# A change to a kernel

A Trainium2 kernel in raw Bass. Each change is traced through the code before it is run; then its result is given, and at the end why.

## The inputs

From the reference program:

~~~python
kernel_name = 'mk_decoder_preln_d1_seqx_r4_4030d6'
~~~

The reference program's inputs, by name, type and shape:

~~~text
x: float32 [8, 512, 256]
ctx_1024: float32 [8, 64, 256]
L0_attn_W_in: float32 [1024, 256]
L0_attn_conv_w: float32 [512, 1, 4]
L0_attn_conv_b: float32 [512]
L0_attn_W_x: float32 [96, 512]
L0_attn_W_dt: float32 [512, 64]
L0_attn_b_dt: float32 [512]
L0_attn_A_log: float32 [512, 16]
L0_attn_D_skip: float32 [512]
L0_attn_W_out: float32 [256, 512]
L0_xattn_Wq: float32 [256, 256]
L0_xattn_bq: float32 [256]
L0_xattn_Wk: float32 [256, 256]
L0_xattn_bk: float32 [256]
L0_xattn_Wv: float32 [256, 256]
L0_xattn_bv: float32 [256]
L0_xattn_Wo: float32 [256, 256]
L0_xattn_bo: float32 [256]
L0_ffn_Wfc_s: float32 [256, 1024]
L0_ffn_bfc_s: float32 [1024]
L0_ffn_Wproj_s: float32 [1024, 256]
L0_ffn_bproj_s: float32 [256]
L0_ffn_Wr: float32 [256, 8]
L0_ffn_Wfc: float32 [8, 256, 1024]
L0_ffn_bfc: float32 [8, 1024]
L0_ffn_Wproj: float32 [8, 1024, 256]
L0_ffn_bproj: float32 [8, 256]
~~~

## The kernel

This version passes the check below. Parts that the changes do not touch are left out, as marked.

~~~python
def build(nc, d):
    import concourse.bass as bass
    from concourse import mybir
    from contextlib import ExitStack
    BF16 = mybir.dt.bfloat16
    F32, F32R, I32 = mybir.dt.float32, mybir.dt.float32r, mybir.dt.int32
    ALU = mybir.AluOpType
    ACT = mybir.ActivationFunctionType
    AX = mybir.AxisListType.X
    P = 128
    B, L, D = d["x"].shape
    N = B * L
    TILES, TB = N // P, L // P
    KD = D // P
    S = d["ctxT"].shape[2] // B
    EI, NS = d["W_outT"].shape[0], 16
    KE = EI // P
    R = d["W_dtT"].shape[0]
    H = 16
    DK = D // H
    HH = H // KD
    NP = H // 2
    PW = 2 * DK
    E = d["Wfc"].shape[0]
# ... lines 25 to 30 stand in the diff
    GATE, TOK = D, D + E
    SCALE = DK ** -0.5
    BIG = 1e30
    out = d["out"]
    ctx = ExitStack()
    with ctx:
        class Place:
            def __init__(self, at):
                self.at = at
            def __call__(self, name, shape, dt=F32):
                held = 4
                for n in shape[1:]:
                    held *= n
                t = nc.alloc_sbuf_tensor_at(name, list(shape), dt, offset=self.at)
                self.at += -(-held // 64) * 64
                return t
        sb = Place(-(-nc.sbuf_base // 64) * 64)
        X = sb("X", [P, TILES, D])
        ident = sb("ident", [P, P])
# ... lines 50 to 63 left out
        PS = ctx.enter_context(nc.psum_tensor("PS", [P, 8, 512], F32))
        RG = nc.dram_tensor("routed_rows", [E * ROOM, ROW], F32, kind="Internal").ap()
        def phase_sems(c, names):
            return [c.enter_context(nc.semaphore(n)) for n in names.split()]
# ... lines 68 to 71 left out
        def pool_wait(pool, sem, value):
            pool.wait_ge(sem, value)
            pool.sem_inc(pool_waits, 1)
        def norm_stats(link, tiles):
# ... lines 76 to 78 left out
            nc.vector.sem_inc(bn_waits, 1)
# ... lines 80 to 82 left out
        def norm_rstd(pool, done, before):
            nc.gpsimd.tensor_tensor(vare[:], mv[:, :, 1], eps4, ALU.add).then_inc(done, 1)
            pool_wait(pool, done, before + 1)
# ... lines 86 to 96 left out
        def low(eng, out, whole, high):
            return eng.tensor_tensor(out, whole, high.bitcast(F32), ALU.subtract)
# ... lines 99 to 105 left out
        prior = sb.at
        fcraw = sb("fcraw", [P, KD, HID])
        prraw = sb("prraw", [P, KH, D])
        wfs = [sb("wfs" + n, [P, KD, HID], F32R) for n in "hl"]
        wps = [sb("wps" + n, [P, KH, D], F32R) for n in "hl"]
        slot_bytes = 4 * KE * L
        sz = Place(prior)("sz", [P, SLOTS, KE * L])
        ab = Place(max(sb.at, prior + 4 * B * KE * L))
# ... lines 114 to 117 left out
        hT_at = ab.at
# ... lines 119 to 123 left out
        ctx2_at = ab.at
# ... lines 125 to 128 left out
        bfc_at = ab.at
        ab.at += 256
        win_at = ab.at
        kbd_at = win_at + 4 * 2 * KD * EI
        split_at = kbd_at + 4 * B * KD * HG * S
        def first_stage():
            hT = Place(hT_at)("hT", [P, 2, KD, L])
            winp = [Place(win_at + 4 * i * KD * EI)("win" + n, [P, KD, EI], F32R) for i, n in enumerate("hl")]
            kbd = Place(kbd_at)("kbd", [P, B, KD, HG * S])
            cU = Place(kbd_at)("cU", [P, G, NA * NE])
            tmp = Place(split_at)
            wouts = [tmp("wout" + n, [P, KE, D], F32R) for n in "hl"]
            hTl = tmp("hTl", [P, 2, KD, L], F32R)
            gh1_at = tmp.at
            tmp.at += slot_bytes
            gh = [Place(prior + (SLOTS + i) * slot_bytes)("gh%d" % (i // 2), [P, KE * L], F32R) for i in (0, 2)]
            ksb = Place(gh1_at)("ksb", [P, 2, NA, P])
# ... lines 146 to 148 left out
            powers = Place(prior + 3 * slot_bytes)("powers", [P, G, NB + NA])
            gl = Place(prior)("gl", [P, SLOTS, KE * L], F32R)
            tmp = Place(prior + (SLOTS + 1) * slot_bytes)
# ... lines 152 to 167 left out
            x_in = phase_sems(ctx, " ".join("x_in_%d" % b for b in range(B)))
            hn_ready = phase_sems(ctx, "hn_ready_by_dve hn_ready_by_pool")
            (consts_in, w_in, win_in, kv_in, wout_in, late_in, small_mm, ones_ready, alog_ready, alog_exp, dlt_ready,
# ... lines 171 to 173 left out
             k_ready, bv_ready, bo_psum, bo_ready) = phase_sems(ctx, """consts_in w_in win_in kv_in wout_in late_in
# ... lines 175 to 182 left out
            def first_sync(sp, small_loads, up_load, down_load):
                def x_load(b):
                    sp.dma_start(X[:, b * TB:(b + 1) * TB, :],
                                 d["x"][b].rearrange("(t p) d -> p t d", p=P)).then_inc(x_in[b], 16)
                x_load(0)
                for dst, src in ((ident[:], d["ident"]), (small[:], d["small"])):
# ... lines 189 to 218 left out
            def first_tensor(pe, first_rows, first_queries, first_scores, second_rows):
# ... lines 220 to 224 left out
                def transposes(b):
                    for half in hn_ready:
                        pe.wait_ge(half, b + 1)
                    if b:
                        rows_split(b - 1)
                    for t in range(TB):
                        for k in range(KD):
                            last = nc.tensor.transpose(PS[:, 4 + k, t * P:(t + 1) * P],
                                                       hn[:, t, k * P:(k + 1) * P], ident[:])
                    last.then_inc(hT_psum, 1)
# ... lines 235 to 266 left out
                def kernel_turn(half):
# ... lines 268 to 273 left out
                    for a in range(NA):
                        for j in range(2):
                            rows = slice(NB * j, NB * (j + 1))
                            last = nc.tensor.transpose(PS[:, bank + j, a * NB:(a + 1) * NB], ksb[rows, half, a, :],
                                                       ident[rows, rows])
# ... lines 279 to 295 left out
                def out_part(b, part=range(TB)):
# ... lines 297 to 299 left out
                    for t in part:
                        if b and t % 2 == 0:
                            pe.wait_ge(x1_ready, 2 * (b - 1) + t // 2 + 1)
                        for e in range(KE):
                            at = e * L + t * P
                            last = product(PS[:, 6 + t // 2, (t % 2) * D:(t % 2 + 1) * D],
                                           (gh[b % 2][:, at:at + P], gl[:, b % SLOTS, at:at + P]),
# ... lines 307 to 331 left out
                for i, src in enumerate((rate, coef)):
                    last = nc.tensor.transpose(PS[:, 7, P + G * i:P + G * (i + 1)], src[:], ident[0:G, 0:G])
# ... lines 334 to 354 left out
                first_rows()
# ... lines 356 to 369 left out
            def first_vector(dve, first_rows, first_queries, second_rows, first_maxima, last_maxima):
# ... lines 371 to 377 left out
                def stats_part(b):
                    dve.wait_ge(x_in[b], 16)
# ... lines 380 to 388 left out
                def x_low(b):
                    if b >= 2:
                        dve.wait_ge(z_psum, KE * (b - 1))
                    for k in range(KD):
                        dve.wait_ge(hT_high, KD * b + k + 1)
                        low(nc.vector, hTl[:, b % 2, k, :], PS[:, 4 + k, :], hTh[:, b % 2, k, :]).then_inc(hT_low, 1)
# ... lines 395 to 426 left out
                def gate_low(b):
                    dve.wait_ge(g_high, b + 1)
                    low(nc.vector, gl[:, b % SLOTS, :], sz[:, b % SLOTS, :], gh[b % 2][:]).then_inc(g_low, 1)
# ... lines 430 to 478 left out
                low(nc.vector, winp[1][:], win[:], winp[0][:]).then_inc(win_split, 1)
# ... lines 480 to 496 left out
                low(nc.vector, wouts[1][:], wout[:], wouts[0][:]).then_inc(wout_split, 1)
# ... lines 498 to 522 left out
                first_rows()
# ... lines 524 to 528 left out
                nc.vector.tensor_copy(ident16[:], ident[:])
# ... lines 530 to 542 left out
            def first_scalar(act, first_rows, first_queries):
# ... lines 544 to 635 left out
                first_rows()
# ... lines 637 to 639 left out
            def first_gpsimd(pool):
                nc.gpsimd.memset(vbd[:], 0.0).then_inc(vz, 1)
                nc.gpsimd.memset(onesbd[:], 0.0).then_inc(vz, 1)
                pool_wait(pool, vz, 2)
                for m in range(KD):
                    for h in range(2):
                        nc.gpsimd.memset(onesbd[h * S:(h + 1) * S, m, 2 * m + h:2 * m + h + 1], 1.0).then_inc(vz, 1)
                        pool_wait(pool, vz, 3 + 2 * m + h)
                pool_wait(pool, consts_in, 32)
# ... lines 649 to 654 left out
                for b in range(B):
                    pool_wait(pool, hn_var, b + 1)
                    norm_rstd(pool, hn_rstd, 2 * b)
                    pool_wait(pool, hn_rstd, 2 * b + 2)
                    if b:
                        pool_wait(pool, hT_psum, b)
                    norm_apply(b, nc.gpsimd, range(BY_DVE[b], TB)).then_inc(hn_ready[1], 1)
                    if b == 5:
                        pool_wait(pool, raw_psum, 2)
                        pool_wait(pool, kT_ready, KD)
# ... lines 665 to 669 left out
                pool_wait(pool, k_ready, KD * B)
                pool_wait(pool, hn_var, B + 1)
# ... lines 672 to 675 left out
        def attention_stage():
            tmp = Place(kbd_at + 4 * B * KD * HG * S)
            gap = Place(sb.at)
            old = Place(win_at)
            NG = P // 32
# ... lines 681 to 691 left out
            used = Place(ctx2_at)
# ... lines 693 to 695 left out
            bps_at = used.at
            causalT = tmp("causalT", [P, S])
            causalT16 = tmp("causalT16", [P, S], BF16)
            late_at = tmp.at
            hTp_at = Place(hT_at)
            hTp = [hTp_at("hTb" + n, [P, KD, L], F32R) for n in "hl"]
            lowrow = small[:, 20:21]
            (hn_var, hn_rstd, hn_ready, hT_psum, hT_ready, q_psum, qT_ready, bo_added, n_psum, n_max, mx_twice,
             mxT_psum, mx_high, mx_ready, s_psum, p_ready, o_psum, o_divided, oT_high, oT_ready, y_psum, x2_ready,
             s_chain, ws_in, ws_high, ws_low, hT_high, w_high, w_split, t_in, consts_ready,
             mx_zeroed, den_psum, den_ready, dT_psum, rec_ready, r_psum, o_copied, recs_ready) = phase_sems(
# ... lines 707 to 728 left out
            def attention_tensor(pe):
                def transpose_x(b, i):
# ... lines 731 to 738 left out
                    for t in pair(i):
                        for k in range(KD):
                            last = nc.tensor.transpose(PS[:, x_bank(b, i), (k * 2 + t % 2) * P:(k * 2 + t % 2 + 1) * P],
                                                       hn[:, t, k * P:(k + 1) * P], ident[:])
# ... lines 743 to 755 left out
                def row_scores(b, t):
# ... lines 757 to 762 left out
                    for m in range(KD):
                        for half in range(2):
                            rows = slice(half * P // 2, (half + 1) * P // 2)
                            at = PS[:, 4 + half, :].rearrange("p (i m n) -> p i m n", i=2, m=KD)[:, :, m, :]
                            last = nc.tensor.matmul(
                                at, qT[rows, b % 2, m, t * P:(t + 1) * P],
# ... lines 769 to 776 left out
                def transpose_maxima(b):
# ... lines 778 to 782 left out
                    for t in range(TB):
                        last = nc.tensor.transpose(PS[:, MB, t * P:(t + 1) * P], mxpad[:, t, :], ident[:])
# ... lines 785 to 804 left out
                def weigh_values(b):
# ... lines 806 to 811 left out
                    for m in range(KD):
                        for j in range(NG):
                            at = (m * NG + j) * PW
                            last = nc.tensor.matmul(PS[32 * j:32 * j + 32, m, :], vbd[:, b, at:at + PW],
                                                    prT[:, m, j, :], start=True, stop=True, skip_group_check=True)
                    last.then_inc(o_psum, 1)
                def transpose_sums(b):
                    pe.wait_ge(den_ready, b + 1)
                    for t in range(TB):
                        last = nc.tensor.transpose(PS[:, 3, t * P:(t + 1) * P], denT[:, t * P:(t + 1) * P], ident[:])
                    last.then_inc(dT_psum, 1)
                def spread_inverse(b):
                    for m in range(KD):
                        pe.wait_ge(recs_ready, KD * b + m + 1)
                        for t in range(TB):
                            last = nc.tensor.transpose(PS[:, 2 + m, t * P:(t + 1) * P], recs[:, m, t, :], ident[:])
                    last.then_inc(r_psum, 1)
                def project_o(b, i, tiles=None, bank=YB):
# ... lines 830 to 834 left out
                    for t in tiles or pair(i):
# ... lines 836 to 839 left out
                        if t % 2:
                            last.then_inc(y_psum, 1)
                def first_rows():
                    for i in range(2):
                        transpose_x(0, i)
# ... lines 845 to 848 left out
                first[1](pe, first_rows, first_queries, lambda t: row_scores(0, t), lambda i: transpose_x(1, i))
# ... lines 850 to 881 left out
            def attention_scalar(act):
# ... lines 883 to 912 left out
                def o_high(b, m):
                    act.wait_ge(o_divided, b + 1)
                    if b:
                        act.wait_ge(y_psum, 2 * b)
                    nc.scalar.activation(oTp[0][:, m, :], oT[:, m, :], ACT.Copy).then_inc(oT_high, 1)
                def first_rows():
                    nc.scalar.activation(wqp[0][:], wq[:], ACT.Copy).then_inc(w_high, 1)
                    for i in range(2):
                        x_high(0, i)
# ... lines 922 to 925 left out
                first[2](act, first_rows, first_queries)
# ... lines 927 to 957 left out
            def attention_gpsimd(pool):
                def rstds(i):
                    pool_wait(pool, hn_var, i + 1)
                    norm_rstd(pool, hn_rstd, 2 * i)
                def add_bo(b):
                    pool_wait(pool, hn_ready, TB * b + TB)
# ... lines 964 to 967 left out
                pool.sem_inc(hn_rstd, 2)
                rstds(1)
                nc.gpsimd.memset(mxpad[:], 0.0).then_inc(mx_zeroed, 1)
                pool_wait(pool, bo_ready, 1)
# ... lines 972 to 977 left out
            def attention_vector(dve):
# ... lines 979 to 992 left out
                def x_low(b, i):
                    dve.wait_ge(hT_high, 2 * b + i + 1)
                    cols = slice(2 * i * P, 2 * (i + 1) * P)
                    low(nc.vector, hTp[1][:, :, cols], PS[:, x_bank(b, i), :].rearrange("p (k n) -> p k n", k=KD),
# ... lines 997 to 1020 left out
                def o_low(b, m):
                    dve.wait_ge(oT_high, KD * b + m + 1)
                    low(nc.vector, oTp[1][:, m, :], oT[:, m, :], oTp[0][:, m, :]).then_inc(oT_ready, 1)
                def residual(b, i, bank=YB):
                    dve.wait_ge(bo_added, TB * b + 2 * i + 2)
                    dve.wait_ge(y_psum, 2 * b + i + 1)
                    xs = X[:, TB * b + 2 * i:TB * b + 2 * i + 2, :].rearrange("p t d -> p (t d)")
                    nc.vector.tensor_tensor(xs, xs, PS[:, bank, :], ALU.add).then_inc(x2_ready, 1)
                def first_rows():
                    norm_apply(0).then_inc(hn_ready, TB)
                def first_queries():
                    dve.wait_ge(w_high, 1)
                    low(nc.vector, wqp[1][:], wq[:], wqp[0][:]).then_inc(w_split, 1)
# ... lines 1034 to 1036 left out
                def second_rows():
# ... lines 1038 to 1043 left out
                    low(nc.vector, wop[1][:], wo[:], wop[0][:]).then_inc(w_split, 1)
# ... lines 1045 to 1054 left out
                dve.sem_inc(hn_var, 1)
                first[4](dve, first_rows, first_queries, second_rows, first_maxima, last_maxima)
# ... lines 1057 to 1060 left out
                for b in range(B - 1):
# ... lines 1062 to 1088 left out
                    if 0 < b < 5:
# ... lines 1090 to 1092 left out
                        low(nc.vector, parts[1][:, part], whole[:, part], parts[0][:, part]).then_inc(ws_low, 1)
# ... lines 1094 to 1100 left out
        with ExitStack() as c:
            tmp = Place(sb.at)
            wfc = [tmp("wfc" + n, [P, 2, KD, HID], F32R) for n in "hl"]
            wpr = [tmp("wpr" + n, [P, 2, KH, D], F32R) for n in "hl"]
            odd_at = tmp.at - 4 * KH * D
            even_at = tmp.at - 2 * 4 * 2 * KH * D - 4 * KD * HID
            bfc = Place(bfc_at)("bfc", [P, E, KH])
            early = Place(win_at)
            carry = early("carry", [P, E])
            (w_in, hn_var, hn_rstd, hn_ready, hT_psum, hT_ready, h_psum, h_ready, y_psum, x3_ready,
             l_psum, l_read, chosen, r_psum, r_read, gates_exp, slots_ready, rows_ready, hn_copied, scattered,
             bias_added, carry_ready, pads_stored, stored, s_chain, pads_zeroed, wr_split, hT_high,
             l_ready, raw_in, e_high, e_low, lT_psum, lT_ready, ends_ready, wr_in) = phase_sems(
                ctx, """c_w_in c_hn_var c_hn_rstd c_hn_ready c_hT_psum c_hT_ready c_h_psum c_h_ready c_y_psum
                c_x3_ready c_l_psum c_l_read c_chosen c_r_psum c_r_read c_gates_exp c_slots_ready c_rows_ready
                c_hn_copied c_scattered c_bias_added c_carry_ready c_pads_stored c_stored c_chain
                c_pads_zeroed c_wr_split c_hT_high c_l_ready c_raw_in c_e_high c_e_low c_lT_psum c_lT_ready
                c_ends_ready c_wr_in""")
            HELD = 4
            tbl = early("tbl", [P, 2 * E], I32)
            def load_weights(pool, e):
                pool.dma_start(fcraw[:], d["Wfc"][bass.ds(e, 1)].rearrange("a (k p) n -> p (a k) n",
                                                                           p=P)).then_inc(raw_in, 16)
                pool.dma_start(prraw[:], d["Wproj"][bass.ds(e, 1)].rearrange("a (k p) n -> p (a k) n",
                                                                             p=P)).then_inc(raw_in, 16)
            def split_high(par):
                for k in range(KD):
                    nc.scalar.activation(wfc[0][:, par, k], fcraw[:, k], ACT.Copy).then_inc(e_high, 1)
                for k in range(KD):
# ... lines 1130 to 1138 stand in the diff
            tok = early("tok", [P, TB])
            lg = early("lg", [P, 8, TB, E])
            oh = early("oh", [P, 2, TB, E])
            both = early("both", [P, TB, E], BF16)
            triones = early("triones", [P, 2, P], BF16)
            m4 = early("m4", [P, 8, TB])
            meta = early("meta", [P, TB, ROW - D])
            slot = early("slot", [P, TB, 2], I32)
            slotc = early("slotc", [P, TB, 2], I32)
            ends = early("ends", [P, E], I32)
            cnt = early("cnt", [P, 4, E])
            xT_even, xT_odd = Place(even_at), Place(odd_at)
            xTs = [[xT_even("xT0" + n, [P, KD, L], F32R) for n in "hl"], [xT_odd("xT1" + n, [P, KD, L], F32R) for n in "hl"]]
            bps = Place(bps_at)("bps", [P, D])
            tm = Place(kbd_at)
# ... lines 1154 to 1159 stand in the diff
            lT = late("lT", [E, L])
            cmp_ = Place(tm.at)("cmp", [P, E, NBR - 1])
            W_IN = 16 * 3
            def shared_sync(sp):
                sp.wait_ge(att_s_psum, 2 * NG * (B - 1))
                sp.dma_start(wr[:], d["Wr"].rearrange("(k p) e -> p k e", p=P)).then_inc(wr_in, 16)
                for dst, src in ((bfs[:], d["bfc_s"]), (bps[:], d["bproj_s"].to_broadcast([P, D])),
                                 (bfc[:], d["bfc"])):
                    sp.dma_start(dst, src).then_inc(w_in, 16)
                ov = out.rearrange("(t p) d -> p t d", p=P)
                def store(b):
                    sp.wait_ge(x3_ready, TB * b + 2 * TB)
                    sp.dma_start(ov[:, TB * b:TB * b + TB, :], X[:, TB * b:TB * b + TB, :]).then_inc(stored, 16)
                for b in range(B - 2):
                    store(b)
                sp.wait_ge(pads_zeroed, 1)
                sp.dma_start(out[N:N + BLK, :].rearrange("(h p) d -> p h d", p=P),
                             pads[:, :, 0:D]).then_inc(stored, 16)
                sp.wait_ge(ends_ready, 1)
                ends_of = [sp.value_load(ends[0:1, e:e + 1], min_val=e * ROOM, max_val=e * ROOM + N)
                           for e in range(E)]
                for end in ends_of:
                    sp.dma_start(RG[bass.ds(end, BLK), :].rearrange("(h p) c -> p h c", p=P),
# ... lines 1183 to 1192 stand in the diff
                        pe.wait_ge(lT_ready, b)
                        pe.wait_ge(r_read, b)
                    for t in range(TB):
                        for k in range(KD):
                            last = nc.tensor.transpose(PS[:, 4 + k, t * P:(t + 1) * P],
                                                       hn[:, t, k * P:(k + 1) * P], ident[:])
                    last.then_inc(hT_psum, 1)
                def up(b, js):
                    for j in js:
                        pe.wait_ge(h_ready, KH * b + j + 1)
                        js = slice(j * P, (j + 1) * P)
                        for k in range(KD):
                            last = product(PS[:, j % 4, :], [w[:, k, js] for w in wfs],
                                           [x[:, k, :] for x in xTs[b % 2]], k == 0, k == KD - 1)
                        last.then_inc(h_psum, 1)
# ... lines 1208 to 1213 left out
                def transpose_logits(b):
                    pe.wait_ge(lT_ready, b + 1)
                    pe.sem_inc(pe_waits, 1)
                    for t in range(TB):
                        last = nc.tensor.transpose(PS[:, 5, t * E:(t + 1) * E], lT[0:E, t * P:(t + 1) * P],
                                                   ident[0:E, 0:E])
# ... lines 1220 to 1231 left out
                def down(b, tiles):
                    for t in tiles:
                        if t % 2 == 0:
                            pe.wait_ge(x3_ready, TB * b + t + 2)
                        for j in range(KH):
                            if t == 0:
                                pe.wait_ge(l_ready, KH * b + j + 1 + 2)
                            last = product(PS[:, 6 + t // 2, (t % 2) * D:(t % 2 + 1) * D],
                                           [h[:, j, t * P:(t + 1) * P] for h in hid],
                                           [w[:, j, :] for w in wps], j == 0, j == KH - 1)
                        if t % 2:
                            last.then_inc(y_psum, 1)
                def whole(b, first=2):
                    if b < B - 1:
                        transposes(b + 1)
                    up(b, range(first, 5))
                    if b < B - 1:
                        logits(b + 1)
                    up(b, range(5, KH))
                    if b < B - 1:
                        transpose_logits(b + 1)
                    down(b, range(2))
# ... lines 1254 to 1261 stand in the diff
                key_scores, project_o, weigh_values, transpose_sums, spread_inverse = attention[1](pe)
                key_scores(B - 1, 0)
                transposes(0)
                project_o(B - 2, 0)
                key_scores(B - 1, 1)
                pe.wait_ge(wr_split, 2)
                logits(0)
                weigh_values(B - 1)
                transpose_sums(B - 1)
                project_o(B - 2, 1)
                transpose_logits(0)
                spread_inverse(B - 1)
                pe.wait_ge(att_ws_low, TB)
                pe.wait_ge(att_o_copied, B)
# ... lines 1276 to 1295 left out
            def shared_scalar(act):
# ... lines 1297 to 1300 left out
                def gelus(b, js):
                    for j in js:
                        act.wait_ge(h_psum, KH * b + j + 1)
                        nc.scalar.activation(hid[0][:, j, :], PS[:, j % 4, :], ACT.Gelu_apprx_tanh,
                                             bias=bfs[:, j:j + 1])
                        act.wait_ge(l_ready, KH * b + j + 1)
                        nc.scalar.activation(act32[:, j % 2, :], PS[:, j % 4, :], ACT.Gelu_apprx_tanh,
                                             bias=bfs[:, j:j + 1]).then_inc(h_ready, 1)
# ... lines 1309 to 1332 left out
                act.sem_inc(h_ready, HELD)
# ... lines 1334 to 1356 left out
            def shared_gpsimd(pool):
                def rstds(b):
                    pool_wait(pool, hn_var, b + 1)
                    norm_rstd(pool, hn_rstd, 2 * b)
                def add_bias(b):
                    pool_wait(pool, hn_ready, b + 1)
# ... lines 1363 to 1365 left out
                def send_rows(b):
                    pool_wait(pool, slots_ready, b + 1)
                    nc.gpsimd.tensor_copy(rows[:, :, D:ROW], meta[:]).then_inc(rows_ready, 1)
                    nc.gpsimd.tensor_copy(slotc[:], slot[:]).then_inc(rows_ready, 1)
                    pool_wait(pool, rows_ready, 2 * b + 4)
                    pool_wait(pool, hn_copied, b + 1)
                    for t in range(TB):
                        for m in range(2):
                            nc.gpsimd.indirect_dma_start(
                                out=RG, out_offset=bass.IndirectOffsetOnAxis(ap=slotc[:, t, m:m + 1], axis=0),
                                in_=rows[:, t, :], in_offset=None).then_inc(scattered, 16)
                attention[3](pool)
                pool_wait(pool, w_in, W_IN)
                pool_wait(pool, att_ws_low, TB)
                load_weights(pool, 0)
                pool_wait(pool, att_s_psum, 2 * NG * B)
                nc.gpsimd.memset(pads[:], 0.0).then_inc(pads_zeroed, 1)
                pool.sem_inc(rows_ready, 2)
                pool.sem_inc(hn_rstd, 2)
                add_bias(0)
                rstds(1)
                add_bias(1)
                for b in range(B):
                    send_rows(b)
                    if b < B - 2:
# ... lines 1391 to 1397 stand in the diff
                n = [0]
                def link(ins):
                    n[0] += 1
                    ins.then_inc(s_chain, 1)
                    dve.wait_ge(s_chain, n[0])
                def tiles(b):
                    return [X[:, TB * b + t, :] for t in range(TB)]
                def stats_part(b):
                    norm_stats(link, tiles(b)).then_inc(hn_var, 1)
                def apply_part(b):
                    if not isinstance(b, int) or b:
                        dve.wait_ge(hT_psum, b)
                        dve.wait_ge(hn_copied, b)
# ... lines 1411 to 1434 left out
                def lows(b, js):
                    for j in js:
                        dve.wait_ge(h_ready, KH * b + j + 1 + HELD)
                        low(nc.vector, hid[1][:, j, :], act32[:, j % 2, :], hid[0][:, j, :]).then_inc(l_ready, 1)
                def x_low(b):
                    for k in range(KD):
                        dve.wait_ge(hT_high, KD * b + k + 1)
                        low(nc.vector, xTs[b % 2][1][:, k, :], PS[:, 4 + k, :],
# ... lines 1443 to 1457 left out
                def place_gates(b):
# ... lines 1459 to 1464 left out
                    link(nc.vector.tensor_tensor(meta[:, :, 0:E], lg[:, 4, :, :], lg[:, 5, :, :], ALU.add))
                    nc.vector.tensor_copy(meta[:, :, E], tok[:]).then_inc(slots_ready, 1)
                    dve.wait_ge(slots_ready, b + 1)
                    link(nc.vector.tensor_scalar(tok[:], tok[:], float(L), None, ALU.add))
                def residual(b, halves):
                    dve.wait_ge(bias_added, TB * b + TB)
                    for i in halves:
                        dve.wait_ge(y_psum, 2 * b + i + 1)
                        xs = X[:, bass.ds(TB * b + 2 * i, 2), :].rearrange("p t d -> p (t d)")
# ... lines 1474 to 1478 left out
                dve.sem_inc(hn_var, 1)
                dve.sem_inc(x3_ready, TB)
                dve.sem_inc(l_ready, 2)
# ... lines 1482 to 1487 left out
                link(nc.vector.memset(meta[:], 0.0))
# ... lines 1489 to 1493 left out
                low(nc.vector, wrp[1][:], wr[:], wrp[0][:]).then_inc(wr_split, 1)
# ... lines 1495 to 1542 left out
                low(nc.vector, wfc[1][:, 0], fcraw[:], wfc[0][:, 0]).then_inc(e_low, 1)
                lows(B - 1, range(2, 4))
                low(nc.vector, wpr[1][:, 0], prraw[:], wpr[0][:, 0]).then_inc(e_low, 1)
                lows(B - 1, range(4, KH))
                link(nc.vector.tensor_tensor(cnt[:, 0, :], carry[:], ebase, ALU.subtract))
                for j in range(1, NBR - 1):
                    nc.vector.tensor_scalar(cmp_[:, :, j - 1], cnt[:, 0, :], float(BLK * j), None,
                                            ALU.is_gt)
                link(nc.vector.memset(cmp_[:, :, NBR - 2], 1.0))
# ... lines 1552 to 1557 left out
                residual(B - 1, range(1))
                routed_first()
                residual(B - 1, range(1, 2))
                dve.wait_ge(x3_ready, TB * B + TB)
            shared_done = (y_psum, 2 * B)
            def routed_stage():
                tm = Place(first_rows.at)
                meta = tm("metae", [P, 2, ROW - D])
                gate = tm("gate", [P, 2])
                toki = tm("toki", [P, 2], I32)
                xTp = [tm("xTe" + n, [P, KD, BLK], F32R) for n in "hl"]
                act32 = tm("act32e", [P, 2, BLK])
                bpr = tm("bpr", [P, E, D])
                be = tm("be", [P, 2, KH])
# ... lines 1572 to 1579 stand in the diff
                    return (eng.value_load(tbl[0:1, bass.ds(e, 1)], min_val=1, max_val=NBR - 1),
                            eng.value_load(tbl[0:1, bass.ds(E + e, 1)], min_val=0, max_val=2 * N // BLK + E))
                def every_block(eng, body, head=None):
                    eng.wait_ge(carry_ready, 1)
                    with eng.Fori(0, E // 2) as pair:
                        for par in range(2):
                            e = pair * 2 + par
                            if head:
                                head(pair, e, par)
                            count, before = blocks_of(eng, e)
                            with eng.Fori(0, count) as i:
# ... lines 1591 to 1599 stand in the diff
                    every_block(sp, load_next)
# ... lines 1601 to 1623 stand in the diff
                        for j in range(KH):
                            pe.wait_ge(h_ready, g * KH + j + 1)
                            for k in range(KD):
# ... lines 1627 to 1633 stand in the diff
                                if h == 0:
                                    pe.wait_ge(l_ready, g * KH + j + 1 + 2)
                                last = product(PS[:, 5 + h, 0:D], [x[:, j, h * P:(h + 1) * P] for x in hid],
                                               [w[:, par, j, :] for w in wpr], j == 0, j == KH - 1)
                            last.then_inc(y_psum, 1)
                    every_block(pe, one, lambda pair, e, par: pe.wait_ge(e_low, e * 2 + 2))
# ... lines 1640 to 1647 stand in the diff
                            bias = be[:, par, j:j + 1]
                            act.wait_ge(h_psum, g * KH + j + 1)
                            nc.scalar.activation(hid[0][:, j, :], PS[:, j % 4, 0:BLK], ACT.Gelu_apprx_tanh, bias=bias)
                            act.wait_ge(l_ready, g * KH + j + 1)
                            nc.scalar.activation(act32[:, j % 2, :], PS[:, j % 4, 0:BLK], ACT.Gelu_apprx_tanh,
                                                 bias=bias).then_inc(h_ready, 1)
                        x_high(g + 1)
                        with act.If(i * E + e < E - 1):
                            act.wait_ge(raw_in, e * 32 + 64)
                            split_high(1 - par)
                    def head(pair, e, par):
                        nc.scalar.activation(be[:, par, :], bfc[:, bass.ds(e, 1), :].rearrange("p a j -> p (a j)"),
                                             ACT.Copy).then_inc(be_ready, 1)
                        act.wait_ge(be_ready, e + 1)
                    x_high(0)
                    act.wait_ge(*shared_done)
                    act.wait_ge(xT_ready, 1)
                    nc.scalar.dma_start(bpr[:].rearrange("p e d -> p (e d)"),
                                        d["bproj"].to_broadcast([P, E * D])).then_inc(b_in, 16)
                    every_block(act, gelus, head)
                def routed_gpsimd(pool):
                    pool.sem_inc(y_sent, 1)
                    pool_wait(pool, stored, 16 * B + 16)
                    def send(g, e, par, i):
                        for h in range(2):
                            pool_wait(pool, y_read, g * 2 + 3 + h)
                            nc.gpsimd.indirect_dma_start(
                                out=out, out_offset=bass.IndirectOffsetOnAxis(ap=toki[:, h:h + 1], axis=0),
                                in_=y[:, h, :], in_offset=None, compute_op=ALU.add).then_inc(added, 16)
                        pool_wait(pool, added, g * 32 + 32)
                        pool.sem_inc(y_sent, 1)
                        with pool.If(i * E + e < E - 2):
                            pool_wait(pool, e_low, e * 2 + 4)
                            load_weights(pool, nc.s_assert_within(e + 2, 2, E - 1,
                                                                  skip_runtime_bounds_check_because="the If"))
                    every_block(pool, send)
                def routed_vector(dve):
                    dve.sem_inc(y_read, 2)
                    def one(g, e, par, i):
# ... lines 1687 to 1697 stand in the diff
                                dve.wait_ge(e_high, e * 2 * KD + 2 * KD + k + 1)
                                last = low(nc.vector, wfc[1][:, 1 - par, k], fcraw[:, k], wfc[0][:, 1 - par, k])
                            last.then_inc(e_low, 1)
                        dve.wait_ge(b_in, 16)
                        for h in range(2):
                            last = nc.vector.tensor_scalar(gated[:, h, :],
                                                           bpr[:, bass.ds(e, 1), :].rearrange("p a d -> p (a d)"),
                                                           gate[:, h:h + 1], None, ALU.mult)
                        last.then_inc(bias_gated, 1)
                        dve.wait_ge(bias_gated, g + 1)
                        for h in range(2):
                            dve.wait_ge(y_psum, g * 2 + h + 1)
                            nc.vector.scalar_tensor_tensor(y[:, h, :], PS[:, 5 + h, 0:D], gate[:, h:h + 1],
                                                           gated[:, h, :], ALU.mult, ALU.add).then_inc(y_read, 1)
# ... lines 1712 to 1722 stand in the diff
                    attention[0](sp)
                    shared_sync(sp)
# ... lines 1725 to 1731 stand in the diff
                    shared_scalar(act)
                    routed[2](act)
                @block.gpsimd
                def _(pool):
                    shared_gpsimd(pool)
# ... lines 1737 to 1743 stand in the diff
           L0_xattn_Wv, L0_xattn_bv, L0_xattn_Wo, L0_xattn_bo, L0_ffn_Wfc_s, L0_ffn_bfc_s, L0_ffn_Wproj_s,
           L0_ffn_bproj_s, L0_ffn_Wr, L0_ffn_Wfc, L0_ffn_bfc, L0_ffn_Wproj, L0_ffn_bproj):
    import numpy as np
    import concourse.bacc as bacc
    from concourse import mybir
    from concourse.bass_utils import run_bass_kernel_spmd
    nd = np.asarray
    P = 128
    Bb, L, D = nd(x).shape
    S = nd(ctx_1024).shape[1]
    E, _, HID = nd(L0_ffn_Wfc).shape
    ROOM = Bb * L + 2 * P
    EI = nd(L0_attn_W_out).shape[1]
    HH = 8
# ... lines 1758 to 1768 left out
    sel = np.zeros((P, 2, 2, S), np.float32)
    for r in range(P):
        if r % 32 < 8:
            sel[r, r % 4 // 2, r % 2] = -1.0
    sel = sel.reshape(P, -1)
    causal = np.where(np.arange(S)[None, :] > np.arange(P)[:, None], np.float32(-1e30), np.float32(0))
    arrays = {
        "x": nd(x),
        "ctxT": np.ascontiguousarray(nd(ctx_1024).reshape(Bb * S, D).T).reshape(D // P, P, Bb * S),
        "W_inT": nd(L0_attn_W_in)[EI:].T, "W_xT": nd(L0_attn_W_x).T, "W_dtT": nd(L0_attn_W_dt).reshape(G, EI // G, -1).transpose(2, 1, 0).reshape(-1, EI),
        "b_dt": nd(L0_attn_b_dt).reshape(G, -1), "D_skip": nd(L0_attn_D_skip).reshape(-1, P).T,
        "A_log": nd(L0_attn_A_log).reshape(G, -1), "W_outT": nd(L0_attn_W_out).T,
        "Wq": nd(L0_xattn_Wq), "Wk": nd(L0_xattn_Wk), "Wv": nd(L0_xattn_Wv), "Wo": nd(L0_xattn_Wo),
        "bq": nd(L0_xattn_bq).reshape(-1, P).T, "bk": nd(L0_xattn_bk).reshape(-1, P).T,
# ... lines 1783 to 1789 stand in the diff
        "small": small, "causal": np.tile(causal, (1, HH)),
        "causalT": np.tile(np.where(np.arange(S)[:, None] > np.arange(S)[None, :], np.float32(-1e30), np.float32(0)), (2, 1)),
        "sel": sel,
        "steps": np.tile(np.concatenate([np.arange(L // 8), np.arange(8) * (L // 8)]).astype(np.float32), (P, 1)),
    }
    nc = bacc.Bacc("TRN2", target_bir_lowering=False, num_devices=1)
    feeds, aps = {}, {}
    for name, a in arrays.items():
        a = np.ascontiguousarray(a)
        feeds["in_" + name] = a
        aps[name] = nc.dram_tensor("in_" + name, a.shape, mybir.dt.from_np(a.dtype), kind="ExternalInput").ap()
    aps["out"] = nc.dram_tensor("out_rows", (ROOM, D), mybir.dt.float32, kind="ExternalOutput").ap()
    build(nc, aps)
    r = run_bass_kernel_spmd(nc, [feeds], core_ids=[0])
    return r.results[0]["out_rows"][:Bb * L].reshape(Bb, L, D)
~~~

## The check

Each version is built for the chip and then run in the instruction-level simulator with its race detector on. The run must end, and the outputs must be finite and agree with the reference within bounds. A version can fail by a data race, a semaphore race, a deadlock, NaN or inf, wrong values, a read of memory that it has not written, or a refusal by the build. The simulator fills memory that was never written with NaN and refuses most reads of bytes that still belong to an earlier tile.

## Change 1, to the kernel above

~~~diff
--- before.py
+++ after.py
@@ -25,6 +25,7 @@
     HID = d["Wfc"].shape[2]
     KH = HID // P
     BLK = 2 * P
+    SQ = 32
     ROOM = N + BLK
     NBR = ROOM // BLK
     ROW = 272
@@ -1130,9 +1131,12 @@
                     ks = slice(k * KH // KD, (k + 1) * KH // KD)
                     nc.scalar.activation(wpr[0][:, par, ks], prraw[:, ks], ACT.Copy).then_inc(e_high, 1)
             first_rows = Place(win_at + 4096)
-            xr = first_rows("xr", [P, 2, ROW])
+            xb = first_rows("xb", [P, BLK // SQ, KD * SQ])
+            metar = first_rows("metar", [P, 2, ROW - D])
             x_in, = phase_sems(ctx, "d_x_in")
             rg = RG.rearrange("(n h p) c -> n p h c", h=2, p=P)
+            rgx = RG.rearrange("(n t j) c -> n j t c", t=BLK // SQ, j=SQ)
+            X_IN = 16 * (P // SQ + 1)
             wr = early("wr", [P, KD, E])
             wrp = [early("wr" + n, [P, KD, E], F32R) for n in "hl"]
             bfs = early("bfs", [P, KH])
@@ -1154,6 +1158,7 @@
             act32 = tm("act32", [P, 2, L])
             tm.at += 512
             hid = [tm("hid" + n, [P, KH, L], F32R) for n in "hl"]
+            rows_at = tm.at
             rows = tm("rows", [P, TB, ROW])
             pads = tm("pads", [P, 2, ROW])
             late = Place(late_at)
@@ -1183,10 +1188,13 @@
                                  pads[:]).then_inc(pads_stored, 16)
                 sp.wait_ge(pads_stored, 16 * E)
                 sp.wait_ge(scattered, 16 * 2 * TB * B)
-                sp.dma_start(xr[:], rg[0].rearrange("p h c -> p h c")).then_inc(x_in, 16)
+                for q in range(P // SQ):
+                    sp.dma_start(xb[q * SQ:(q + 1) * SQ],
+                                 rgx[0, :, :, q * KD * SQ:(q + 1) * KD * SQ]).then_inc(x_in, 16)
+                sp.dma_start(metar[:], rg[0, :, :, D:ROW]).then_inc(x_in, 16)
                 for b in range(B - 2, B):
                     store(b)
-            def shared_tensor(pe, routed_first):
+            def shared_tensor(pe):
                 def transposes(b):
                     pe.wait_ge(hn_ready, b + 1)
                     if not isinstance(b, int) or b:
@@ -1254,8 +1262,6 @@
                     if b < B - 1:
                         ranks(b + 1)
                     down(b, range(2, 3))
-                    if b == B - 1:
-                        routed_first()
                     down(b, range(3, TB))
                     if b < B - 1:
                         up(b + 1, range(2))
@@ -1391,7 +1397,7 @@
                         rstds(b + 2)
                         add_bias(b + 2)
                 pool_wait(pool, e_low, 2)
-                pool_wait(pool, x_in, 16)
+                pool_wait(pool, x_in, X_IN)
                 load_weights(pool, 1)
                 pool_wait(pool, scattered, 16 * 2 * TB * B)
             def shared_vector(dve, routed_first):
@@ -1572,8 +1578,8 @@
                 hid = [tm("hide" + n, [P, KH, BLK], F32R) for n in "hl"]
                 y = tm("y", [P, 2, D])
                 gated = tm("gated", [P, 2, D])
-                (x_psum, xT_ready, xr_free, h_psum, h_ready, y_psum, y_read, bias_gated, gate_ready,
-                 added, y_sent, b_in, xT_high, l_ready, be_ready) = phase_sems(c, """d_x_psum d_xT_ready d_xr_free d_h_psum
+                (xT_ready, xr_free, h_psum, h_ready, y_psum, y_read, bias_gated, gate_ready,
+                 added, y_sent, b_in, xT_high, l_ready, be_ready) = phase_sems(c, """d_xT_ready d_xr_free d_h_psum
                     d_h_ready d_y_psum d_y_read d_bias_gated d_gate_ready d_added d_y_sent d_b_in
                     d_xT_high d_l_ready d_be_ready""")
                 def blocks_of(eng, e):
@@ -1591,9 +1597,14 @@
                                 body(before + i, e, par, i)
                 def routed_sync(sp):
                     def load(g, e, par, i):
-                        sp.wait_ge(xr_free, g + 1)
-                        sp.dma_start(xr[:].rearrange("p (a h) c -> p a h c", a=1),
-                                     rg[bass.ds(e * NBR + i, 1)].rearrange("a p h c -> p a h c")).then_inc(x_in, 16)
+                        sp.wait_ge(xr_free, g)
+                        row = bass.ds(e * NBR + i, 1)
+                        for q in range(P // SQ):
+                            sp.dma_start(xb[q * SQ:(q + 1) * SQ].rearrange("p (a t) c -> p a t c", a=1),
+                                         rgx[row, :, :, q * KD * SQ:(q + 1) * KD * SQ].rearrange(
+                                             "a j t c -> j a t c")).then_inc(x_in, 16)
+                        sp.dma_start(metar[:].rearrange("p (a h) c -> p a h c", a=1),
+                                     rg[row, :, :, D:ROW].rearrange("a p h c -> p a h c")).then_inc(x_in, 16)
                     def load_next(g, e, par, i):
                         with sp.If(g > 0):
                             load(g, e, par, i)
@@ -1601,23 +1612,20 @@
                     _, before = blocks_of(sp, E - 1)
                     count, _ = blocks_of(sp, E - 1)
                     load(before + count, E - 1, 1, 0)
-                    sp.wait_ge(x_in, (before + count) * 16 + 16)
+                    sp.wait_ge(x_in, (before + count) * X_IN + X_IN)
                     sp.sem_inc(sp_waits, 1)
-                def transposes(pe, g):
-                    pe.wait_ge(x_in, g * 16 + 16)
-                    if not isinstance(g, int):
-                        pe.wait_ge(xT_ready, g)
-                    for k in range(KD):
-                        for h in range(2):
-                            last = nc.tensor.transpose(PS[:, 4, k * BLK + h * P:k * BLK + (h + 1) * P],
-                                                       xr[:, h, k * P:(k + 1) * P], ident[:])
-                    last.then_inc(x_psum, 1)
+                xt = Place(rows_at)("xt", [P, BLK // SQ, KD, SQ])
+                def squares(n):
+                    return xTp[n][:].rearrange("p k (t j) -> p k t j", j=SQ)
+                def turn(dve, g):
+                    dve.wait_ge(x_in, g * X_IN + X_IN)
+                    nc.vector.tensor_copy(meta[:], metar[:])
+                    nc.vector.transpose(xt[:].rearrange("p t k j -> p (t k j)"),
+                                        xb[:].rearrange("p t c -> p (t c)")).then_inc(xr_free, 1)
                 def take(dve, g):
-                    dve.wait_ge(x_psum, g + 1)
                     dve.wait_ge(xT_high, g + 1)
-                    low(nc.vector, xTp[1][:].rearrange("p k n -> p (k n)"), PS[:, 4, :],
-                        xTp[0][:].rearrange("p k n -> p (k n)")).then_inc(xT_ready, 1)
-                    nc.vector.tensor_copy(meta[:], xr[:, :, D:ROW]).then_inc(xr_free, 1)
+                    low(nc.vector, squares(1), xt[:].rearrange("p t k j -> p k t j"),
+                        squares(0)).then_inc(xT_ready, 1)
                 def routed_tensor(pe):
                     def one(g, e, par, i):
                         pe.wait_ge(xT_ready, g + 1)
@@ -1627,7 +1635,6 @@
                                 last = product(PS[:, j % 4, 0:BLK], [w[:, par, k, j * P:(j + 1) * P] for w in wfc],
                                                [x[:, k, :] for x in xTp], k == 0, k == KD - 1)
                             last.then_inc(h_psum, 1)
-                        transposes(pe, g + 1)
                         for h in range(2):
                             pe.wait_ge(y_read, g * 2 + h + 1)
                             for j in range(KH):
@@ -1640,8 +1647,8 @@
                 def routed_scalar(act):
                     act.sem_inc(h_ready, HELD)
                     def x_high(g):
-                        act.wait_ge(x_psum, g + 1)
-                        nc.scalar.activation(xTp[0][:].rearrange("p k n -> p (k n)"), PS[:, 4, :],
+                        act.wait_ge(xr_free, g + 1)
+                        nc.scalar.activation(squares(0), xt[:].rearrange("p t k j -> p k t j"),
                                              ACT.Copy).then_inc(xT_high, 1)
                     def gelus(g, e, par, i):
                         for j in range(KH):
@@ -1687,11 +1694,11 @@
                         for j in range(KH):
                             dve.wait_ge(h_ready, g * KH + j + 1 + HELD)
                             low(nc.vector, hid[1][:, j, :], act32[:, j % 2, :], hid[0][:, j, :]).then_inc(l_ready, 1)
-                        dve.wait_ge(xr_free, g + 2)
                         dve.wait_ge(y_sent, g + 1)
                         nc.vector.tensor_copy(gate[:], meta[:, :, bass.ds(e, 1)].rearrange("p h a -> p (h a)"))
                         nc.vector.tensor_copy(toki[:], meta[:, :, E]).then_inc(gate_ready, 1)
                         dve.wait_ge(gate_ready, g + 1)
+                        turn(dve, g + 1)
                         take(dve, g + 1)
                         with dve.If(i * E + e < E - 1):
                             for k in range(KD):
@@ -1712,11 +1719,10 @@
                         with dve.If(i * E + e < E - 1):
                             dve.wait_ge(e_high, e * 2 * KD + 4 * KD)
                             low(nc.vector, wpr[1][:, 1 - par], prraw[:], wpr[0][:, 1 - par]).then_inc(e_low, 1)
-                    dve.sem_inc(xr_free, 1)
                     dve.sem_inc(l_ready, 2)
                     every_block(dve, one)
-                return (routed_sync, routed_tensor, routed_scalar, routed_gpsimd, routed_vector), transposes, take
-            routed, first_transposes, first_take = routed_stage()
+                return (routed_sync, routed_tensor, routed_scalar, routed_gpsimd, routed_vector), turn, take
+            routed, first_turn, first_take = routed_stage()
             with nc.Block() as block:
                 @block.sync
                 def _(sp):
@@ -1725,7 +1731,7 @@
                     routed[0](sp)
                 @block.tensor
                 def _(pe):
-                    shared_tensor(pe, lambda: first_transposes(pe, 0))
+                    shared_tensor(pe)
                     routed[1](pe)
                 @block.scalar
                 def _(act):
@@ -1737,7 +1743,10 @@
                     routed[3](pool)
                 @block.vector
                 def _(dve):
-                    shared_vector(dve, lambda: first_take(dve, 0))
+                    def routed_first():
+                        first_turn(dve, 0)
+                        first_take(dve, 0)
+                    shared_vector(dve, routed_first)
                     routed[4](dve)
 def kernel(x, ctx_1024, L0_attn_W_in, L0_attn_conv_w, L0_attn_conv_b, L0_attn_W_x, L0_attn_W_dt, L0_attn_b_dt,
            L0_attn_A_log, L0_attn_D_skip, L0_attn_W_out, L0_xattn_Wq, L0_xattn_bq, L0_xattn_Wk, L0_xattn_bk,
@@ -1783,7 +1792,8 @@
         "bv": nd(L0_xattn_bv).reshape(-1, P).T, "bo": nd(L0_xattn_bo).reshape(1, -1),
         "Wfc_s": nd(L0_ffn_Wfc_s), "bfc_s": nd(L0_ffn_bfc_s).reshape(-1, P).T,
         "Wproj_s": nd(L0_ffn_Wproj_s), "bproj_s": nd(L0_ffn_bproj_s).reshape(1, -1),
-        "Wr": nd(L0_ffn_Wr), "Wfc": nd(L0_ffn_Wfc), "bfc": nd(L0_ffn_bfc).reshape(E, -1, P).transpose(2, 0, 1),
+        "Wr": nd(L0_ffn_Wr), "Wfc": nd(L0_ffn_Wfc).reshape(E, 4, D // P, P // 4, HID).transpose(0, 2, 1, 3, 4).reshape(E, D, HID),
+        "bfc": nd(L0_ffn_bfc).reshape(E, -1, P).transpose(2, 0, 1),
         "Wproj": nd(L0_ffn_Wproj), "bproj": nd(L0_ffn_bproj).reshape(1, -1),
         "ident": np.eye(P, dtype=np.float32),
         "tri": np.triu(np.ones((P, P), np.float32), 1),
~~~

### Trace

1. The diff, in order.
 - `SQ = 32`.
 - `xr` gives way to `xb [P, 8, 64]` and `metar [P, 2, 16]`. `rgx` and `X_IN` are new.
 - `rows_at` marks the address of `rows`.
 - `shared_sync`: one load becomes four square loads plus one of meta columns, all on `x_in`.
 - `shared_tensor` loses `routed_first`.
 - The pool waits for `X_IN`.
 - `x_psum` goes from tuple and names.
 - `load` waits `xr_free >= g`, not `g + 1`.
 - PE `transposes` into bank 4 is removed. `turn` (DVE) and `xt` at `rows_at` are new, and `take` reads `xt`.
 - `x_high` waits `xr_free` and reads `xt`.
 - `one` on DVE drops its `xr_free` wait and calls `turn(g + 1)`. The initial `sem_inc(xr_free, 1)` goes.
 - Block wiring changes, and host `Wfc` rows are permuted.

2. Sizes. ROW = 272 with D = 256 gives KD = 2. `xb` is 8*64*4 = 2048 bytes and `metar` is 2*16*4 = 128, both multiples of 64. Together they take 2176, exactly the old `xr` (2*272*4). `first_rows.at` and every tile of the routed stage keep their addresses.

3. Index map. `rgx` is `(n t j) c -> n j t c`, so `xb[32q+j, t, c'] = RG[32t+j, 64q+c']`; source and destination are both [32, 8, 64]. The Trainium skill's Vector engine page says that the DVE transpose works on independent 32x32 blocks. Block number in the free axis is 2t+k, so `xt[32q+a, t, k, j] = RG[32t+j, 64q+32k+a]`. Point check: q=3, k=1, a=5 is feature 229, landing on partition 101, k=1.

4. Do the weights follow? The host reshapes Wfc to (E, 4, 2, 32, HID) as [q, k, a] and transposes to [k, q, a]. New row 128k+32q+a holds old feature 64q+32k+a. For k=1, q=3, a=5 new row 229 holds old feature 192+32+5 = 229. A less symmetric point, k=0, q=1, a=0: new row 32 holds old feature 64, and partition 32, k=0 of `xt` carries feature 64. `load_weights` puts row k*128+p at `fcraw[p, k]`. Contraction agrees. `Wfc_s` serves the shared expert, whose `xTs` are unchanged. Token column is 32t+j in `squares`, the natural order within the block, so `gate[:, h]` and `toki` still match rows h*128+p.

5. Operands. `squares(n)` is [128, 2, 8, 32], and `xt` permuted to `p k t j` has the same shape with three free dims of steps 32, 64, 1. Tensor_tensor takes three 3-D patterns besides the partitions, so it fits; the activation fits too. The dynamic load is [32, 1, 8, 64] on both sides, last dim contiguous. `metar` gets [128, 1, 2, 16]. The transpose is SBUF to SBUF, fp32 both ways, [128, 512], both dims multiples of 32. The skill lists no dtype limit for it.

6. Does `xt` at `rows_at` hit a live tile? From the printed lines `rows_at = kbd_at + 4096 + 512 + 2*KH*L*4`, with kbd_at = win_at + 16*EI. With L = 512, and taking EI = 512 and KH = 8, it is win_at + 45568. Routed tiles start at win_at + 6272: metae 128, gate 64, toki 64, xTe 4096, act32e 2048, bpr 8192 (E = 8), be 64, hide 16384, y 2048, gated 2048, ending at win_at + 41408. They stay below. `xt` takes 2048 of the 4352 bytes of `rows`, so `pads` is untouched.

7. Is `rows` finished when `xt` is first written? Scatter DMAs read `rows`. SP waits `scattered >= 16*2*TB*B` before issuing any `x_in` load, and `turn(0)` waits `x_in >= 80`. That orders every scatter before the transpose.

8. `x_in` counts. X_IN = 16*5 = 80. First group: 80. `load_next` skips g=0; load(1) waits `xr_free >= 1`, which comes from `turn(0)`'s transpose after `x_in >= 80`. The middle trip, load(5), waits 5, reached by `turn(4)`. With T blocks, the last load(T) waits T, from `turn(T-1)` in `one(T-2)`; `turn(T)` waits 80T+80, and SP's final wait is the same number. No group starts before the previous group is complete and seen, and each wait names a group's full total, so the DMAs of a later group cannot fill an earlier group's count. The pool's `>= 80` is met only by the first group.

9. `metar` is read by the copy ahead of the transpose, and only the transpose increments `xr_free`. Can load(g+1) overwrite early? The PSUM page calls the VectorE queue strict FIFO, which alone concerns issue. The DRAIN section of the Vector page says that the next op does not start until the pipe empties, apart from unheld ones. The transpose's increment covers the copy ahead of it too; the printed `gate`/`toki` pair uses the same covering increment. The overwriting DMA follows that increment, so the read is ordered.

10. Write-after-read on `xt`: `turn(g+1)` against ACT's `x_high(g)` and DVE's low(g). `take(g)` waited `xT_high >= g+1`, closing the ACT read. DVE low(g) precedes the later `gate_ready` wait in `one(g)`, whose increment comes from a later DVE instruction. Closed.

11. The removed bank-4 path also protected `xTp` from overwriting while PE reads block g. Now `x_high(g+1)` comes after the gelus loop, whose final wait is `h_psum >= g*KH+KH`; PE matmuls reading `xTp` have completed. DVE's low waits on `xT_high >= g+2`, behind it.

12. On the first trip, `xTp[0]` overlaps shared `act32` (from win_at + 8192). The old `x_psum` followed PE's `l_ready` waits. Now `residual(B-1, range(1))` waits `y_psum >= 2B-1`; PE's `down` at t=0 waited every `l_ready`, so the lows are finished before `turn(0)` increments `xr_free`. ACT's own gelus are earlier on its queue, and the lows waited for their `h_ready` before `turn(0)`, whose `xr_free` `x_high(0)` waits for.

13. Removed `dve.wait_ge(xr_free, g + 2)`: did it order the read of `meta`? The copy precedes the transpose in `turn(g)`; `xr_free` leads to `xT_high >= g+1`, awaited in `take(g)`. `turn(g+1)` rewrites `meta` only after `gate_ready >= g+1`.

14. Cycles? DVE in `one(g)` waits for load(g+1), which needs `turn(g)`; then for ACT `x_high(g+1)`, which needs gelus(g), fed by lows already done. PE one(g+1) needs only `xT_ready`. At first, SP's loads need scatters, issued by the pool before its own `x_in` wait. No loop. Semaphore tuple and name string both have 14 entries in the same order.

15. Forecast: the riskiest new access is the transpose into the old `rows` bytes, closed by SP's `scattered` wait ahead of `x_in`. Index permutation, counts and the replaced PE ordering all hold. What remains is builder acceptance of the fp32 block transpose. A pass is expected.

Verdict before the run: it passes the check (chance of passing: 85 in 100).

### Result

The version passed the check.

## Why change 1 passed

A near version deadlocked:

~~~text
DeadlockException: Deadlock detected!
simulate(): machine quiescent with 7 timeline(s) still parked — deadlock:
  Core 0: DVE waits for ACT, ACT waits for DVE.
  The program has branches, so an instruction said to be still to come may never run.
  Core 0: DVE is stuck at I-8146 (TensorTensor, kernel.py:99): d_xT_high (Sem249) is 0 and must be >= 1. ACT I-5506 (Activation, kernel.py:1651) would add 1, but ACT is stuck at it; 2 more instructions would add to it.
[cut]
~~~

From that version to this one:

~~~diff
--- before.py
+++ after.py
@@ -1598,5 +1598,5 @@
                 def routed_sync(sp):
                     def load(g, e, par, i):
-                        sp.wait_ge(xr_free, g + 1)
+                        sp.wait_ge(xr_free, g)
                         row = bass.ds(e * NBR + i, 1)
                         for q in range(P // SQ):
@@ -1648,5 +1648,5 @@
                     act.sem_inc(h_ready, HELD)
                     def x_high(g):
-                        act.wait_ge(xr_free, g + 2)
+                        act.wait_ge(xr_free, g + 1)
                         nc.scalar.activation(squares(0), xt[:].rearrange("p t k j -> p k t j"),
                                              ACT.Copy).then_inc(xT_high, 1)
@@ -1720,5 +1720,4 @@
                             dve.wait_ge(e_high, e * 2 * KD + 4 * KD)
                             low(nc.vector, wpr[1][:, 1 - par], prraw[:], wpr[0][:, 1 - par]).then_inc(e_low, 1)
-                    dve.sem_inc(xr_free, 1)
                     dve.sem_inc(l_ready, 2)
                     every_block(dve, one)
~~~

The fragile place is the start-up count of `xr_free`. DVE runs `first_turn(dve, 0)` and `first_take(dve, 0)` inside `shared_vector`, before `routed[4](dve)`. At that point only the transpose in `turn` has raised `xr_free`, to 1. `x_high(0)` waits `act.wait_ge(xr_free, g + 1)`, that is 1, so ACT converts `xt` and raises `xT_high`. `take(0)` then passes.

The near version waited for `g + 2`, that is 2. Its second unit was `dve.sem_inc(xr_free, 1)`, which stood in `routed_vector`, behind the `take(0)` that waits for `xT_high`. The message shows that cycle: DVE is stuck with `d_xT_high` at 0, needing 1, and ACT is stuck at the Activation that would add it. The printed part of the message does not give ACT's semaphore; `xr_free` at 1 against 2 follows from the code.

Once the seed is gone, SP must wait for `g` instead of `g + 1`. `load(g)` then needs g turns, the last being `turn(g - 1)`, whose transpose has finished reading `xb`. `turn(g)` in turn waits for `x_in` at `g * X_IN + X_IN`. The deciding rule comes from the code: an increment that stands behind a wait on the same engine cannot serve that wait.

The trace in hindsight. The forecast was right. Steps 8 and 14 decided it. Step 8 recounts correctly: load(1) waits 1 and load(T) waits T. Step 14 finds no cycle, but does not work out the first `x_high` threshold, 1, against the single increment from `turn(0)`, where the near version stopped.

Step 14 is false in "PE one(g+1) needs only `xT_ready`": `one` also waits on `h_ready`, `y_read` and `l_ready`, and the head waits on `e_low`. The finding survives, since the increments that meet those waits still arrive: on DVE `turn(g + 1)` waits for load(g+1), which needs `turn(g)`, and `take(g + 1)` waits for `x_high(g + 1)`, which needs gelus(g).

Step 11 is false in calling `h_psum >= g*KH+KH` the final wait of the gelus loop: the last wait in its body is `act.wait_ge(l_ready, g * KH + j + 1)`. The finding survives, since the `h_psum` wait of the last j also stands before `x_high(g + 1)`.

Step 6 took EI, KH and E as guesses, while L = 512 follows from the pairing of `hTl[:, b % 2, k, :]` with the 512 columns of `PS[:, 4 + k, :]`; its sums are right for these values. The point checks in steps 3 and 4 rest on D = 256, which the input list gives. The result settles step 15's open doubt: the builder accepts the fp32 block transpose. The chip was not run.

To carry over. When a handshake moves to an engine that runs its first trip before the stage's seeding `sem_inc`, count the semaphore at that first trip for every waiter, and check that no needed increment stands behind a wait it must release.
